# A change to a kernel

A Trainium2 kernel in raw Bass. Each change is traced through the code before it is run; then its result is given, and at the end why.

## The inputs

From the reference program:

~~~python
kernel_name = 'mk_gnn_preln_d4_gnn_r32_df30d0'
~~~

The reference program's inputs, by name, type and shape:

~~~text
x: float32 [3125, 64]
src: int32 [103125]
dst: int32 [103125]
edge_type_16: int32 [103125]
edge_weight: float32 [103125]
L0_gnn_W_key: float32 [64, 64]
L0_gnn_b_key: float32 [64]
L0_gnn_W_query: float32 [64, 64]
L0_gnn_b_query: float32 [64]
L0_gnn_W_value: float32 [64, 64]
L0_gnn_b_value: float32 [64]
L0_gnn_W_skip: float32 [64, 64]
L0_gnn_b_skip: float32 [64]
L1_gnn_W1_l: float32 [64, 128]
L1_gnn_b1: float32 [128]
L1_gnn_W1_r: float32 [64, 128]
L1_gnn_W2_l: float32 [128, 64]
L1_gnn_b2: float32 [64]
L1_gnn_W2_r: float32 [128, 64]
L2_gnn_weight: float32 [16, 64, 64]
~~~

## The kernel

This version passes the check below. Parts that the changes do not touch are left out, as marked.

~~~python
from contextlib import ExitStack
import concourse.bass as bass
from concourse import mybir
N = 3125
D = 64
HID = 128
E = 103125
R = 16
P = 128
BLOCKS = -(-N // P)
FULL_BLOCKS = N // P
TAIL = N - FULL_BLOCKS * P
NPAD = BLOCKS * P
GROUP = 8
SLOTS = 3
TILES = -(-E // (P * GROUP * SLOTS)) * GROUP * SLOTS
ITERS = TILES // (GROUP * SLOTS)
CHUNKS = -(-TILES // P)
COLS = CHUNKS * P
WINDOW = 2 * P
WINDOWS = (BLOCKS + 1) // 2
BANK = 512
ACC_BANKS = 4
CNT0 = 2 * WINDOWS * D
PER_BANK = BANK // P
TCHUNKS = -(-BLOCKS // PER_BANK)
EPS = 1e-5
PASSES = 7
FAR = 4096.0
STRIPE = 16
STRIPES = P // STRIPE
ALL_STRIPES = BLOCKS * STRIPES
CAP = 6
PAIRS = STRIPE * BLOCKS
RING = 5
ROUNDS = BLOCKS // RING
PACE = 2
LATE = ITERS // PACE
EARLY = BLOCKS - LATE
assert 0 < EARLY <= ITERS - BLOCKS and LATE * PACE == ITERS
def build(nc, x, src, dst, etype, weight, w_key, b_key, w_query, b_query, w_value, b_value,
# ... lines 42 to 46 left out
    ALU = mybir.AluOpType
    ACT = mybir.ActivationFunctionType
    AX = mybir.AxisListType
    ctx = ExitStack()
    with ctx:
        def sb(name, shape, dt=f32):
            return ctx.enter_context(nc.sbuf_tensor(name, shape, dt))
        def sem(name):
            return ctx.enter_context(nc.semaphore(name))
        def dram(name, shape, dt=f32):
            return nc.dram_tensor(name, shape, dt, kind="Internal").ap()
# ... lines 58 to 71 left out
        block_row = sb("block_row", [1, COLS], i32)
# ... lines 73 to 79 left out
        ones = sb("ones", [P, P])
# ... lines 81 to 88 left out
        X = sb("X", [P, BLOCKS, D])
        H = sb("H", [P, BLOCKS, D])
        dev = sb("dev", [P, BLOCKS, D])
        sq = sb("sq", [P, BLOCKS, D])
# ... lines 93 to 96 left out
        std = sb("std", [P, BLOCKS])
        rstd = sb("rstd", [P, BLOCKS])
        degree = sb("degree", [P, BLOCKS])
        rdeg = sb("rdeg", [P, BLOCKS])
        agg = sb("agg", [P, BLOCKS, D])
        light = sq
        planes = sb("planes", [P, BLOCKS, 3, D], bf16)
        hT = sb("hT", [D + 1, NPAD])
        ROWS = SLOTS * GROUP * D
        DESK = BLOCKS * 4 * D
        desk = sb("desk", [P, DESK + 4 * ROWS])
        proj = desk[:, 0:DESK].rearrange("p (b n) -> p b n", b=BLOCKS)
        own = proj[:, :, 0:2 * D]
        rel_out = desk[:, 0:4 * R * D].rearrange("p (k n) -> p k n", k=4)
        hot = desk[:, 0:SLOTS * GROUP * WINDOW].rearrange("p (s j w) -> p s j w", s=SLOTS, w=WINDOW)
        rows = desk[:, DESK:DESK + ROWS].rearrange("p (s j d) -> p s j d", s=SLOTS, d=D)
# ... lines 113 to 117 left out
        A = 8 * COLS
        BELOW = ALL_STRIPES + 1
        below = [desk[:, A + k * BELOW * CHUNKS:A + (k + 1) * BELOW * CHUNKS].rearrange("p (g j) -> p g j", j=CHUNKS) for k in range(2)]
        A += 2 * BELOW * CHUNKS
        ends_row = desk[0:1, A:A + 2 * COLS].rearrange("a (k t) -> a k t", k=2)
# ... lines 123 to 126 left out
        assert A + 2 * BELOW <= DESK + 4 * ROWS
        high_i, first_i = (desk[:, k * COLS:(k + 1) * COLS].bitcast(i32) for k in range(2))
        high_f, first_f, left_f, left2_f = (desk[:, k * COLS:(k + 1) * COLS] for k in range(2, 6))
        w_half = [desk[:, (6 * COLS + k * COLS // 2):(6 * COLS + (k + 1) * COLS // 2)].bitcast(bf16) for k in range(3)]
        check_row = desk[0:1, 8 * COLS:9 * COLS]
        check2_row = desk[0:1, 9 * COLS:10 * COLS]
        SPAN = WINDOWS * WINDOW
        A = 0
        BUILD = CAP * PAIRS + CAP * 4 * P + NPAD // 2 + 2 * NPAD
        arena = sb("arena", [P, BUILD])
        dst_col = arena[:, 0:COLS]
        to_col = arena[:, COLS:2 * COLS]
        w_col = arena[:, 2 * COLS:3 * COLS]
# ... lines 140 to 144 left out
        A = CAP * PAIRS
# ... lines 146 to 152 left out
        count_ring = arena[:, 0:RING * NPAD // 2].bitcast(bf16).rearrange("p (s b n) -> p s b n", s=RING, n=P)
# ... lines 154 to 163 left out
        row_i = agg[0:1, :, :].rearrange("a b d -> a (b d)")[:, 0:COLS].bitcast(i32)
        acc = ctx.enter_context(nc.psum_tensor("acc", [P, ACC_BANKS * BANK], f32))
        work = ctx.enter_context(nc.psum_tensor("work", [P, 4, BANK], f32))
        acc_blocks = acc[:, 0:BLOCKS * D].rearrange("p (b d) -> p b d", d=D)
        light_bank = [acc[:, k * BANK:(k + 1) * BANK] for k in range(ACC_BANKS)] + [work[:, k, :] for k in range(TCHUNKS - ACC_BANKS)]
        dense_bank = [work[:, k, :] for k in range(4)] + [acc[:, 0:BANK]]
# ... lines 170 to 172 left out
        fields_ready = sem("fields_ready")
        ends_ready = sem("ends_ready")
        edge_turned = sem("edge_turned")
        edge_copied = sem("edge_copied")
        below_ready, below_summed = sem("below_ready"), sem("below_summed")
        ends_stored, ends_loaded = sem("ends_stored"), sem("ends_loaded")
        setup_done = sem("setup_done")
        var_ready, std_ready = sem("var_ready"), sem("std_ready")
        node_ready = sem("node_ready")
        turned = sem("turned")
        turned_copied = sem("turned_copied")
        product = sem("product")
        product_copied = sem("product_copied")
# ... lines 186 to 189 left out
        acc_free = sem("acc_free")
# ... lines 191 to 200 left out
        weighted0, weighted = sem("weighted0"), sem("weighted")
        stripe_sum, stripe_taken = sem("stripe_sum"), sem("stripe_taken")
        count_full, count_stored = sem("count_full"), sem("count_stored")
        source_full = sem("source_full")
        light_turned, light_taken = sem("light_turned"), sem("light_taken")
        light_full, light_stored = sem("light_full"), sem("light_stored")
        planes_ready = sem("planes_ready")
        count_in = [sem(f"count_in{s}") for s in range(RING)]
        dense_sum, dense_taken = sem("dense_sum"), sem("dense_taken")
        light_in = [sem(f"light_in{s}") for s in range(RING)]
        light_used = [sem(f"light_used{s}") for s in range(RING)]
        staged = sem("staged")
        light_sum, light_copied = sem("light_sum"), sem("light_copied")
# ... lines 214 to 218 left out
        TURNS = ITERS + 1
        EDGE_FIELDS = 4
        FIELD_BANKS = -(-CHUNKS // PER_BANK)
        EDGE_BANKS = EDGE_FIELDS * FIELD_BANKS
        FULL_CHUNKS = E // (P * P)
        MORE = (E - FULL_CHUNKS * P * P) // P
        REST = E - FULL_CHUNKS * P * P - MORE * P
        GATE_BANKS = -(-BLOCKS // 2)
        SAGE1_BANKS = TCHUNKS
        SAGE2_BANKS = -(-BLOCKS // 4)
        REL_BANKS = 2 * BLOCKS
        SHARE = {1: [(0, 1, 2), (3, 4, 5), (6, 7)],
                 PACE: [(0, 1), (2, 3), (4,), (5, 6), (7,), ()]}
        NEAR = {0: 0, 3: 1}
        COUNTS, WEIGHTS = 0, 1
        def schedule(eng, p, iteration):
            if p == 0:
                with eng.Fori(0, BLOCKS) as i:
                    iteration(i, COUNTS, i, 0, 1)
                with eng.Fori(BLOCKS, BLOCKS + EARLY) as i:
                    iteration(i, WEIGHTS, i - BLOCKS, 0, 1)
                if BLOCKS + EARLY < ITERS:
                    with eng.Fori(BLOCKS + EARLY, ITERS) as i:
                        iteration(i, None, None, 0, 1)
            else:
                with eng.Fori(0, LATE) as r:
                    for u in range(PACE):
                        iteration(r * PACE + u, WEIGHTS, r + EARLY, u, PACE)
        block = ctx.enter_context(nc.Block())
        @block.sync
        def _(sp):
# ... lines 250 to 260 left out
            sp.wait_ge(ends_stored, 16)
            sp.dma_start(ends_row.rearrange("a k t -> a (k t)"), ends_d.rearrange("(a k) j q -> a (k j q)", a=1)).then_inc(ends_loaded, 16)
            def by_block(tab):
                return tab.rearrange("(b p) d -> p b d", p=P)
# ... lines 265 to 270 left out
                def store_lights(begin, end):
                    with sp.Fori(begin, end) as b:
                        sp.wait_ge(light_full, b + 1)
                        sp.sem_inc(store_turn, 1)
                        sp.dma_start(light_d[bass.ds(b, 1), :, :].rearrange("a p n -> (a p) n"), light_strip).then_inc(light_stored, 16)
# ... lines 276 to 323 left out
        def _(pool):
# ... lines 325 to 340 left out
            def gather(to, tab, idx, done):
                pool.indirect_dma_start(to, None, tab, bass.IndirectOffsetOnAxis(ap=idx, axis=0)).then_inc(done, 16)
            def near(p):
                q = NEAR[p]
                with pool.Fori(0, ITERS) as i:
                    for s in range(SLOTS):
                        pool.wait_ge(idx_ready[s], i + (q * TURNS + 1))
                        pool.wait_ge(slot_open[s], i + (q * TURNS + 1))
                        pool.sem_inc(slot_taken, 1)
                        for j in range(GROUP):
                            if p == 0:
                                gather(qv_rows[:, s, j, :], qv_tab, idx_slot[:, s, j:j + 1], gathered[s])
                                gather(key_rows[:, s, j, :], key_tab, key_slot[:, s, j:j + 1], gathered[s])
                            else:
                                gather(rows[:, s, j, :], rel_tab, idx_slot[:, s, j:j + 1], gathered[s])
            def everywhere(p):
                tab = (qv_tab, node_tab[1], node_tab[2], rel_tab, node_tab[4], node_tab[5], node_tab[6])[p]
                if p not in (0, 3):
                    pool.wait_ge(node_tab_stored, 16 * (1, 2, 3, 4, 5)[p - 1 if p < 3 else p - 2])
                with pool.Fori(0, TILES) as t:
                    pool.wait_ge(all_idx, t + (p * TILES + 1))
                    pool.sem_inc(slot_taken, 1)
                    gather((qv_rows if p == 0 else rows)[:, 0, 0, :], tab, idx_slot[:, 0, 0:1], all_rows[p])
                    if p == 0:
                        gather(key_rows[:, 0, 0, :], key_tab, key_slot[:, 0, 0:1], all_rows[p])
# ... lines 366 to 379 left out
        def _(vec):
            n = 0
            def done(last):
                nonlocal n
                last.then_inc(vec_step, 1)
                n += 1
                vec.wait_ge(vec_step, n)
            vec.memset(hT[D:D + 1, :], 1.0).then_inc(row_const, 1)
            vec.memset(b2_sb[:, :], 0.0).then_inc(row_const, 1)
            vec.wait_ge(edges_in, 12 * 16)
            vec.tensor_copy(src_f, src_raw)
            vec.tensor_copy(rel_f, et_raw)
            done(vec.tensor_copy(dst_f, dst_raw))
            vec.scalar_tensor_tensor(rel_f, src_f, float(R), rel_f, ALU.mult, ALU.add).then_inc(fields_ready, 1)
            vec.tensor_reduce(tile_min[:, :], dst_f, AX.X, ALU.min)
            done(vec.scalar_tensor_tensor(real_f, dst_f, float(NPAD), dst_f, ALU.is_lt, ALU.mult))
            done(vec.tensor_reduce(row_max[:, :], real_f, AX.X, ALU.max))
            vec.tensor_tensor(tile_max[:, :], row_max[:, :], tile_min[:, :], ALU.max).then_inc(ends_ready, 1)
            vec.wait_ge(ends_ready, 1)
            vec.wait_ge(pool_const, 14)
            for k, end in enumerate((tile_max, tile_min)):
                vec.tensor_tensor(below[k], end[:, :].unsqueeze(1).to_broadcast([P, BELOW, CHUNKS]),
                                  stripe0[:, :].unsqueeze(2).to_broadcast([P, BELOW, CHUNKS]), ALU.is_lt).then_inc(vec_step, 1)
                n += 1
            vec.wait_ge(vec_step, n)
            for k in range(2):
                vec.tensor_reduce(n_below[:, k, :], below[k], AX.X, ALU.add).then_inc(below_ready, 1)
            m = 0
            for field in (dst_col, to_col, rel_col[:, :], w_col):
                for c in range(FIELD_BANKS):
                    vec.wait_ge(edge_turned, m + 1)
                    size = min(PER_BANK, CHUNKS - PER_BANK * c) * P
                    vec.tensor_copy(field[:, c * BANK:c * BANK + size], work[:, m % 3, 0:size]).then_inc(edge_copied, 1)
                    m += 1
            vec.wait_ge(edge_turned, m + 1)
            vec.tensor_copy(ends_t, work[0:CHUNKS, m % 3, 0:2 * P].rearrange("p (k q) -> p k q", k=2)).then_inc(edge_copied, 1)
            m += 1
            vec.wait_ge(edge_copied, m)
# ... lines 418 to 425 left out
                done(vec.tensor_copy(w_half[k], left))
                done(vec.tensor_copy(w_plane[k][:, :], w_half[k]))
                if k < 2:
                    rest = (left_f, left2_f)[k]
                    done(vec.tensor_tensor(rest, left, w_plane[k][:, :], ALU.subtract))
                    left = rest
            for c in range(2):
                vec.wait_ge(edge_turned, m + 1)
                vec.tensor_scalar(first_i[:, c * COLS // 2:(c + 1) * COLS // 2], work[:, m % 3, 0:COLS // 2],
                                  float(N - 1), None, ALU.min).then_inc(edge_copied, 1)
                m += 1
            vec.wait_ge(edge_copied, m)
            done(vec.tensor_scalar(high_i, first_i, 7, None, ALU.arith_shift_right))
            done(vec.tensor_copy(first_f, high_i))
            vec.scalar_tensor_tensor(dst_loc[:, :], first_f, -float(P), dst_col, ALU.mult, ALU.add)
            vec.wait_ge(ends_loaded, 16)
            done(vec.tensor_scalar(row_i[:, :], ends_row[:, 0, :], float(N - 1), None, ALU.min))
            done(vec.tensor_scalar(block_row[:, :], row_i[:, :], 7, None, ALU.arith_shift_right))
            vec.tensor_tensor(check_row[:, 0:COLS - 1], ends_row[:, 1, 0:COLS - 1], ends_row[:, 0, 1:COLS], ALU.subtract)
            done(vec.tensor_tensor(check2_row, ends_row[:, 1, :], ends_row[:, 0, :], ALU.subtract))
            done(vec.tensor_reduce(found[:, 0:1], check_row[:, 0:COLS - 1], AX.X, ALU.max))
            done(vec.tensor_scalar(check_row, check2_row, -float(P), None, ALU.add))
            done(vec.tensor_reduce(found[:, 1:2], check_row, AX.X, ALU.max))
            vec.tensor_scalar(check_row, ends_row[:, 0, :], float(NPAD), None, ALU.is_lt)
            done(vec.tensor_scalar(check2_row, check2_row, 1.0, None, ALU.is_lt))
            done(vec.tensor_tensor(check_row, check_row, check2_row, ALU.mult))
            done(vec.tensor_reduce(found[:, 2:3], check_row, AX.X, ALU.max))
            vec.wait_ge(below_summed, 1)
            sums = work[0:1, 3, 0:2 * BELOW].rearrange("a (k g) -> a k g", k=2)
            done(vec.tensor_copy(n_below[0:1, :, :], sums))
            vec.tensor_copy(first_tile[:, :], n_below[0:1, 0, 0:ALL_STRIPES])
# ... lines 457 to 459 left out
            done(vec.tensor_reduce(worst[:, :], found[:, :], AX.X, ALU.max))
            vec.tensor_scalar(spread[:, :], worst[:, :], 0.0, None, ALU.is_gt).then_inc(setup_done, 1)
            vec.wait_ge(setup_done, 1)
            far = vec.value_load(spread[0:1, 0:1], min_val=0, max_val=1)
            wide = [P, BLOCKS, D]
            def layernorm(nth):
                done(vec.tensor_reduce(row_sum[:, :], X[:, :, :], AX.X, ALU.add))
                done(vec.tensor_scalar(mean[:, :], row_sum[:, :], 1.0 / D, None, ALU.mult))
                done(vec.tensor_tensor(dev[:, :, :], X[:, :, :], mean[:, :].unsqueeze(2).to_broadcast(wide), ALU.subtract))
                done(vec.tensor_tensor(sq[:, :, :], dev[:, :, :], dev[:, :, :], ALU.mult))
                done(vec.tensor_reduce(sq_sum[:, :], sq[:, :, :], AX.X, ALU.add))
                vec.tensor_scalar(var[:, :], sq_sum[:, :], 1.0 / D, EPS, ALU.mult, ALU.add).then_inc(var_ready, 1)
                vec.wait_ge(std_ready, nth)
                done(vec.reciprocal(rstd[:, :], std[:, :]))
                done(vec.tensor_tensor(dev[:, :, :], dev[:, :, :], rstd[:, :].unsqueeze(2).to_broadcast(wide), ALU.mult))
            def split(of):
                done(vec.tensor_copy(planes[:, :, 0, :], of))
                done(vec.tensor_tensor(dev[:, :, :], of, planes[:, :, 0, :], ALU.subtract))
                done(vec.tensor_copy(planes[:, :, 1, :], dev[:, :, :]))
                done(vec.tensor_tensor(sq[:, :, :], dev[:, :, :], planes[:, :, 1, :], ALU.subtract))
                vec.tensor_copy(planes[:, :, 2, :], sq[:, :, :]).then_inc(planes_ready, 1)
            def build_stripe(kind, b, k):
                g = b * STRIPES + k
                step = kind * ALL_STRIPES + k + 1
                t = vec.value_load(first_tile[0:1, bass.ds(g, 1)], min_val=0, max_val=COLS - CAP)
                vec.wait_ge(stripe_sum, b * STRIPES + step)
                vec.tensor_scalar(rel_pair[:, k % 2, :], pair_col[:, bass.ds(t, CAP)], pair0[:, bass.ds(g, 1)], None,
                                  ALU.subtract).then_inc(rel_ready, 1)
                for c in range(CAP):
                    last = vec.tensor_scalar(low_hot[:, k % 2, c, 0, :], iota_h[:, 0:P], low_col[:, bass.ds(t + c, 1)], None, ALU.is_equal)
                last.then_inc(low_ready, 1)
                vec.wait_ge(rel_ready, b * STRIPES + step)
                for c in range(CAP):
                    last = vec.tensor_scalar(pair_hot[:, k % 2, c, :], iota_h[:, :], rel_pair[:, k % 2, c:c + 1], None, ALU.is_equal)
                last.then_inc(build_hot[k % 2], 1)
                if kind == WEIGHTS:
                    vec.wait_ge(low_ready, b * STRIPES + step)
                    vec.tensor_tensor(low_hot[:, k % 2, :, 1, :], low_hot[:, k % 2, :, 0, :],
                                      w_plane[0][:, bass.ds(t, CAP)].unsqueeze(2).to_broadcast([P, CAP, P]), ALU.mult).then_inc(weighted0, 1)
            def near(p):
                q = NEAR[p]
                idx = rel_col if p == 3 else src_col
                ROWS16 = 16 * GROUP * (2 if p == 0 else 1)
                before = q * 2 * ITERS * 16 * GROUP
                def indices(s, t):
                    if p == 0:
                        vec.tensor_copy(key_slot[:, s, :], key_col[:, bass.ds(t, GROUP)])
                    vec.tensor_copy(idx_slot[:, s, :], idx[:, bass.ds(t, GROUP)]).then_inc(idx_ready[s], 1)
                def iteration(i, kind, b, u, pace):
                    for s in range(SLOTS):
                        vec.wait_ge(slot_open[s], i + (q * TURNS + 1))
                        for j in range(GROUP):
                            t = i * (SLOTS * GROUP) + (s * GROUP + j)
                            last = vec.tensor_scalar(hot[:, s, j, :], iota_w[:, :], dst_loc[:, bass.ds(t, 1)], None, ALU.is_equal)
                        if p:
                            last.then_inc(hot_ready[s], 1)
                        vec.wait_ge(gathered[s], i * ROWS16 + (before + ROWS16))
                        indices(s, i * (SLOTS * GROUP) + (SLOTS * GROUP + s * GROUP))
                        if p == 0:
                            vec.tensor_tensor(key_rows[:, s, :, :], key_rows[:, s, :, :],
                                              qv_rows[:, s, :, 0:D], ALU.add).then_inc(gate_in[s], 1)
                        if kind is not None:
                            for k in SHARE[pace][u * SLOTS + s]:
                                build_stripe(kind, b, k)
                        if p == 0:
                            vec.wait_ge(gate_out[s], i + 1)
                            vec.tensor_tensor(rows[:, s, :, :], key_rows[:, s, :, :],
                                              qv_rows[:, s, :, D:2 * D], ALU.mult).then_inc(hot_ready[s], 1)
                for s in range(SLOTS):
                    indices(s, s * GROUP)
                schedule(vec, p, iteration)
            def everywhere(p):
                idx = rel_col if p == 3 else key_col if p >= 4 else src_col
                to = to_col if p >= 4 else dst_col
                with vec.Fori(0, TILES) as t:
                    vec.wait_ge(all_open, t + (p * (TILES + 1) + 1))
                    if p == 0:
                        vec.tensor_copy(key_slot[:, 0, 0:1], key_col[:, bass.ds(t, 1)])
                    vec.tensor_copy(idx_slot[:, 0, 0:1], idx[:, bass.ds(t, 1)]).then_inc(all_idx, 1)
                    last = vec.tensor_scalar(wide_hot, iota_f, to[:, bass.ds(t, 1)],
                                             w_col[:, bass.ds(t, 1)] if p >= 4 else 1.0, ALU.is_equal, ALU.mult)
                    if p:
                        last.then_inc(all_hot, 1)
                    if p == 0:
                        vec.wait_ge(all_rows[p], t * 32 + 32)
                        vec.tensor_tensor(key_rows[:, 0, 0, :], key_rows[:, 0, 0, :],
                                          qv_rows[:, 0, 0, 0:D], ALU.add).then_inc(all_gate_in, 1)
                        vec.wait_ge(all_gate_out, t + 1)
                        vec.tensor_tensor(rows[:, 0, 0, :], key_rows[:, 0, 0, :],
                                          qv_rows[:, 0, 0, D:2 * D], ALU.mult).then_inc(all_hot, 1)
            def means(d):
                with vec.If(far == 0):
                    with vec.Fori(0, ROUNDS) as r:
                        for s in range(RING):
                            vec.wait_ge(dense_sum, r * RING + (d * BLOCKS + s + 1 + RING))
                            vec.tensor_reduce(agg[:, bass.ds(r * RING + s, 1), :].rearrange("p a f -> p (a f)"),
                                              dense_bank[s][:, 0:3 * D].rearrange("p (k f) -> p f k", k=3),
                                              AX.X, ALU.add).then_inc(dense_taken, 1)
                    vec.wait_ge(dense_taken, (d + 1) * BLOCKS + RING)
                    vec.tensor_tensor(agg[:, :, :], agg[:, :, :], rdeg[:, :].unsqueeze(2).to_broadcast(wide), ALU.mult).then_inc(acc_free, 1)
                with vec.Else():
                    everywhere(1 + d)
                    vec.wait_ge(acc_ready, 2 + d)
                    vec.tensor_tensor(agg[:, :, :], acc_blocks, rdeg[:, :].unsqueeze(2).to_broadcast(wide), ALU.mult).then_inc(acc_free, 1)
            vec.wait_ge(x_in, 32)
            layernorm(1)
            vec.tensor_scalar(H[:, :, :], dev[:, :, :], 0.0, None, ALU.max).then_inc(node_ready, 1)
            vec.wait_ge(product_copied, GATE_BANKS)
            done(vec.tensor_tensor(X[:, :, :], X[:, :, :], proj[:, :, 3 * D:4 * D], ALU.add))
            vec.wait_ge(table_stored, 32)
            with vec.If(far == 0):
                near(0)
            with vec.Else():
                everywhere(0)
            vec.sem_inc(dense_taken, RING)
            vec.wait_ge(acc_ready, 1)
            vec.tensor_scalar(degree[:, :], acc[:, CNT0:CNT0 + BLOCKS], 1.0, None, ALU.max)
            done(vec.tensor_tensor(X[:, :, :], X[:, :, :], acc_blocks, ALU.add))
            vec.reciprocal(rdeg[:, :], degree[:, :]).then_inc(acc_free, 1)
            vec.wait_ge(acc_free, 1)
            layernorm(2)
            vec.wait_ge(turned, TCHUNKS)
            vec.tensor_scalar(H[:, :, :], dev[:, :, :], 0.0, None, ALU.max).then_inc(node_ready, 1)
            vec.wait_ge(node_ready, 2)
            vec.sem_inc(node_tab_ready, 1)
# ... lines 585 to 588 left out
            split(own[:, :, 0:D])
            vec.wait_ge(turned, 3 * TCHUNKS)
            means(1)
            vec.wait_ge(acc_free, 3)
            done(vec.tensor_tensor(agg[:, :, :], agg[:, :, :], own[:, :, D:2 * D], ALU.add))
            vec.sem_inc(proj_taken, 1)
            done(vec.scalar_tensor_tensor(X[:, :, :], agg[:, :, :], 0.0, X[:, :, :], ALU.max, ALU.add))
            layernorm(3)
            vec.tensor_scalar(H[:, :, :], dev[:, :, :], 0.0, None, ALU.max).then_inc(node_ready, 1)
            for k in range(4):
                vec.wait_ge(rel_stored[k], 16 * len(range(k, BLOCKS, 4)))
# ... lines 600 to 605 left out
            layernorm(4)
            vec.wait_ge(turned, 4 * TCHUNKS)
            done(vec.tensor_scalar(H[:, :, :], dev[:, :, :], 0.0, None, ALU.max))
            vec.sem_inc(node_tab_ready, 1)
            vec.tensor_copy(light[:, :, :], H[:, :, :]).then_inc(acc_free, 1)
            vec.wait_ge(acc_free, 4)
            for d in range(3):
                with vec.If(far == 0):
# ... lines 614 to 629 left out
        def _(act):
# ... lines 631 to 647 left out
            def root(nth):
                act.wait_ge(var_ready, nth)
                act.activation(std[:, :], var[:, :], ACT.Sqrt).then_inc(std_ready, 1)
            def take_turned(nth, to):
                for c in range(TCHUNKS):
                    size = min(PER_BANK, BLOCKS - PER_BANK * c) * P
                    act.wait_ge(turned, nth * TCHUNKS + c + 1)
                    act.activation(to[0:D, c * BANK:c * BANK + size], work[0:D, c % 4, 0:size], ACT.Copy).then_inc(turned_copied, 1)
            def take_stripe(kind, b, k):
                if kind == COUNTS and k == 0:
                    act.wait_ge(count_stored, b * 16 + 16)
                act.wait_ge(stripe_sum, b * STRIPES + (kind * ALL_STRIPES + k + 3))
                strip = (count_strip, source_strip)[kind]
                act.activation(strip[:, :, k * STRIPE:(k + 1) * STRIPE], work[:, k % 2, 0:PAIRS].rearrange("p (n b) -> p b n", n=STRIPE),
                               ACT.Copy).then_inc(stripe_taken, 1)
            def weight_stripe(b, k):
                t = act.value_load(first_tile[0:1, bass.ds(b * STRIPES + k, 1)], min_val=0, max_val=COLS - CAP)
                act.wait_ge(low_ready, b * STRIPES + (ALL_STRIPES + k + 1))
                for c in range(CAP):
                    for m in range(1, 3):
                        last = act.activation(low_hot[:, k % 2, c, 1 + m, :], low_hot[:, k % 2, c, 0, :], ACT.Copy,
                                              scale=w_plane[m][:, bass.ds(t + c, 1)])
                last.then_inc(weighted, 1)
            def take_block(kind, b):
                take_stripe(kind, b, STRIPES - 1)
                act.wait_ge(stripe_taken, b * STRIPES + (kind * ALL_STRIPES + STRIPES + 2))
                if kind == COUNTS:
                    act.sem_inc(count_full, 1)
                    return
                act.sem_inc(source_full, 1)
                act.wait_ge(light_stored, b * 16 + 16)
                for c in range(TCHUNKS):
                    size = min(PER_BANK, BLOCKS - PER_BANK * c) * P
                    act.wait_ge(light_turned, b * TCHUNKS + (c + 1))
                    act.activation(light_strip[:, c * BANK:c * BANK + size], work[:, 2 + c % 2, 0:size], ACT.Copy).then_inc(light_taken, 1)
                act.wait_ge(light_taken, b * TCHUNKS + (TCHUNKS + 1))
                act.sem_inc(light_full, 1)
            def near(p):
                def iteration(i, kind, b, u, pace):
                    for s in range(SLOTS):
                        if p == 0:
                            act.wait_ge(gate_in[s], i + 1)
                            act.activation(key_rows[:, s, :, :], key_rows[:, s, :, :], ACT.Sigmoid).then_inc(gate_out[s], 1)
                        if kind is not None:
                            for k in SHARE[pace][u * SLOTS + s]:
                                if kind == WEIGHTS:
                                    weight_stripe(b, k)
                                if k:
                                    take_stripe(kind, b, k - 1)
                    if kind is not None and u == pace - 1:
                        take_block(kind, b)
                schedule(act, p, iteration)
            root(1)
            take_turned(0, hT)
            for c in range(GATE_BANKS):
                k = min(2, BLOCKS - 2 * c)
                act.wait_ge(product, c + 1)
# ... lines 705 to 744 left out
            with act.If(far == 0):
                for d in range(3):
                    act.wait_ge(acc_free, 4 + d)
                    cur = H if d == 0 else agg
                    with act.Fori(0, ROUNDS) as r:
                        for s in range(RING):
                            act.wait_ge(light_used[s], r + (d * ROUNDS + 1))
                            act.activation(stage[:, s, :], cur[:, bass.ds(r * RING + s, 1), :].rearrange("p a f -> p (a f)"), ACT.Copy).then_inc(staged, 1)
                    act.wait_ge(light_sum, d + 1)
                    for c in range(ACC_BANKS, TCHUNKS):
# ... lines 755 to 757 left out
        def _(pe):
# ... lines 759 to 762 left out
            for field in (dst_f, src_f, rel_f, w_raw):
                for c in range(FIELD_BANKS):
                    if m >= 3:
                        pe.wait_ge(edge_copied, m - 2)
                    for j in range(min(PER_BANK, CHUNKS - PER_BANK * c)):
                        last = pe.transpose(work[:, m % 3, j * P:(j + 1) * P], field[:, PER_BANK * c + j, :], ident[:, :])
                    last.then_inc(edge_turned, 1)
                    m += 1
                if m == 2 * FIELD_BANKS:
                    pe.wait_ge(below_ready, 2)
                    pe.matmul(work[0:1, 3, 0:2 * BELOW], ones[:, 0:1], n_below.rearrange("p k g -> p (k g)"), start=True, stop=True).then_inc(below_summed, 1)
            pe.wait_ge(edge_copied, m - 2)
            pe.wait_ge(ends_ready, 1)
            pe.transpose(work[0:CHUNKS, m % 3, 0:P], tile_min[:, :], ident[:, :])
            pe.transpose(work[0:CHUNKS, m % 3, P:2 * P], tile_max[:, :], ident[:, :]).then_inc(edge_turned, 1)
            m += 1
            pe.wait_ge(ends_loaded, 16)
            for c in range(2):
                pe.wait_ge(edge_copied, m - 2)
                pe.matmul(work[:, m % 3, 0:COLS // 2], ones[0:1, :], ends_row[:, 0, c * COLS // 2:(c + 1) * COLS // 2], start=True, stop=True).then_inc(edge_turned, 1)
                m += 1
            pe.wait_ge(edge_copied, m)
            pe.wait_ge(setup_done, 1)
            far = pe.value_load(spread[0:1, 0:1], min_val=0, max_val=1)
            def turn(nth, of):
                for c in range(TCHUNKS):
                    if c >= 4:
                        pe.wait_ge(turned_copied, nth * TCHUNKS + c - 3)
                    for j in range(min(PER_BANK, BLOCKS - PER_BANK * c)):
                        last = pe.transpose(work[0:D, c % 4, j * P:(j + 1) * P], of[:, PER_BANK * c + j, :], ident[:, :])
                    last.then_inc(turned, 1)
            def add(lhs, rhs, at):
                return pe.matmul(acc[:, at], lhs, rhs, start=False, stop=True, skip_group_check=True)
            def zero():
                for k in range(ACC_BANKS):
                    last = pe.matmul(acc[:, k * BANK:(k + 1) * BANK], zeros[:, 0:P], zeros[:, :], start=True, stop=True, skip_group_check=True)
                return last
            def finish():
                add(zeros[:, 0:P], zeros[:, 0:1], slice(ACC_BANKS * BANK - 1, ACC_BANKS * BANK)).then_inc(acc_ready, 1)
            def build_stripe(kind, b, k):
                pe.wait_ge(build_hot[k % 2], b * (STRIPES // 2) + (kind * ALL_STRIPES // 2 + k // 2 + 1))
                pe.wait_ge(stripe_taken, b * STRIPES + (kind * ALL_STRIPES + k + 1))
                planes_of = (0,)
                if kind == WEIGHTS:
                    pe.wait_ge(weighted0, b * STRIPES + (k + 1))
                    pe.wait_ge(weighted, b * STRIPES + (k + 1))
                    planes_of = (1, 2, 3)
                for c in range(CAP):
                    for m in planes_of:
                        last = pe.matmul(work[:, k % 2, 0:PAIRS], low_hot[:, k % 2, c, m, :], pair_hot[:, k % 2, c, :],
                                         start=c == 0 and m == planes_of[0], stop=c == CAP - 1 and m == planes_of[-1])
                last.then_inc(stripe_sum, 1)
            def turn_block(b, chunks):
                for c in chunks:
                    if c != 1:
                        pe.wait_ge(light_taken, b * TCHUNKS + max(c, 1))
                    for j in range(min(PER_BANK, BLOCKS - PER_BANK * c)):
                        last = pe.transpose(work[:, 2 + c % 2, j * P:(j + 1) * P], source_strip[:, PER_BANK * c + j, :], ident[:, :])
                    last.then_inc(light_turned, 1)
            def near(p):
                q = NEAR[p]
                zero().then_inc(slot_open[0], 1)
                for s in range(1, SLOTS):
                    pe.sem_inc(slot_open[s], 1)
                def iteration(i, kind, b, u, pace):
                    for s in range(SLOTS):
                        if kind is not None:
                            for k in SHARE[pace][u * SLOTS + s]:
                                build_stripe(kind, b, k)
                        pe.wait_ge(hot_ready[s], i + (q * ITERS + 1))
                        if p:
                            pe.wait_ge(gathered[s], i * (16 * GROUP) + (2 * ITERS + 1) * 16 * GROUP)
                        for j in range(GROUP):
                            t = i * (SLOTS * GROUP) + (s * GROUP + j)
                            to = pe.value_load(block_row[0:1, bass.ds(t, 1)], min_val=0, max_val=BLOCKS - 1)
                            for h in range(2):
                                lhs = hot[:, s, j, h * P:(h + 1) * P]
                                last = add(lhs, rows[:, s, j, :], bass.ds(to * D + h * D, D))
                                if p == 0:
                                    last = add(lhs, ones[:, 0:1], bass.ds(to + (CNT0 + h), 1))
                        last.then_inc(slot_open[s], 1)
                    if kind == WEIGHTS and u == pace - 1:
                        pe.wait_ge(source_full, b + 1)
                        turn_block(b, range(TCHUNKS))
                if p == 0:
                    pe.sem_inc(stripe_sum, 2)
                    pe.sem_inc(dense_sum, RING)
                else:
                    for s in range(RING):
                        pe.sem_inc(light_used[s], 1)
                schedule(pe, p, iteration)
                pe.wait_ge(light_taken, (EARLY if p == 0 else BLOCKS) * TCHUNKS + 1)
                finish()
            def everywhere(p):
                zero().then_inc(all_open, 1)
                with pe.Fori(0, TILES) as t:
                    pe.wait_ge(all_hot, t + (p * TILES + 1))
                    if p:
                        pe.wait_ge(all_rows[p], t * 16 + 16)
                    for b in range(2 * WINDOWS):
                        lhs = wide_hot[:, b * P:(b + 1) * P]
                        last = add(lhs, rows[:, 0, 0, :], slice(b * D, (b + 1) * D))
                        if p == 0:
                            last = add(lhs, ones[:, 0:1], slice(CNT0 + b, CNT0 + b + 1))
                    last.then_inc(all_open, 1)
                finish()
            def counts(d):
                pe.wait_ge(planes_ready, d + 1)
                with pe.Fori(0, ROUNDS) as r:
                    for s in range(RING):
                        pe.wait_ge(count_in[s], r * 16 + (d * ROUNDS * 16 + 16))
                        pe.wait_ge(dense_taken, r * RING + (d * BLOCKS + s + 1))
                        for h in range(BLOCKS):
                            last = pe.matmul(dense_bank[s][:, 0:3 * D], count_ring[:, s, h, :],
                                             planes[:, h, :, :].rearrange("p k f -> p (k f)"), start=h == 0, stop=h == BLOCKS - 1)
                        last.then_inc(dense_sum, 1)
                finish()
            def lights(d):
                for bank in light_bank:
                    pe.matmul(bank, zeros[:, 0:P], zeros[:, :], start=True, stop=True, skip_group_check=True)
                with pe.Fori(0, ROUNDS) as r:
                    for s in range(RING):
                        pe.wait_ge(light_in[s], r * 16 + (d * ROUNDS * 16 + 16))
                        pe.wait_ge(staged, r * RING + (d * BLOCKS + s + 1))
                        for c in range(TCHUNKS):
                            size = min(BANK, NPAD - BANK * c)
                            last = pe.matmul(light_bank[c][0:D, 0:size], stage[:, s, :], light_ring[s][:, c * BANK:c * BANK + size],
                                             start=False, stop=True, skip_group_check=True)
                        last.then_inc(light_used[s], 1)
                pe.matmul(light_bank[-1][0:D, BANK - 1:BANK], zeros[:, 0:D], zeros[:, 0:1], start=False, stop=True,
                          skip_group_check=True).then_inc(light_sum, 1)
                pe.wait_ge(light_copied, (d + 1) * TCHUNKS)
                for b in range(BLOCKS):
                    pe.transpose(acc[:, b * D:(b + 1) * D], hT[0:D, b * P:(b + 1) * P], ident[0:D, 0:D])
                finish()
            pe.wait_ge(weights_in, 15 * 16)
            pe.wait_ge(node_ready, 1)
            turn(0, H)
            pe.wait_ge(turned_copied, TCHUNKS)
            for c in range(GATE_BANKS):
                if c >= 4:
# ... lines 904 to 970 left out
_INS = ['x', 'src', 'dst', 'edge_type_16', 'edge_weight', 'L0_gnn_W_key', 'L0_gnn_b_key', 'L0_gnn_W_query', 'L0_gnn_b_query',
        'L0_gnn_W_value', 'L0_gnn_b_value', 'L0_gnn_W_skip', 'L0_gnn_b_skip', 'L1_gnn_W1_l', 'L1_gnn_b1', 'L1_gnn_W1_r',
        'L1_gnn_W2_l', 'L1_gnn_b2', 'L1_gnn_W2_r', 'L2_gnn_weight']
def kernel(**inputs):
# ... lines 975 to 980 left out
    for name in _INS:
        a = _np.ascontiguousarray(inputs[name])
        arrays[f"in_{name}_dram"] = a
        args.append(nc.dram_tensor(f"in_{name}_dram", a.shape, _mybir.dt.from_np(a.dtype), kind="ExternalInput").ap())
    args.append(nc.dram_tensor("out_0_dram", (N, D), _mybir.dt.float32, kind="ExternalOutput").ap())
# ... lines 986 to 989 left out
~~~

## The check

Each version is built for the chip and then run in the instruction-level simulator with its race detector on. The run must end, and the outputs must be finite and agree with the reference within bounds. A version can fail by a data race, a semaphore race, a deadlock, NaN or inf, wrong values, a read of memory that it has not written, or a refusal by the build. The simulator fills memory that was never written with NaN and refuses most reads of bytes that still belong to an earlier tile.

## Change 1, to the kernel above

~~~diff
--- before.py
+++ after.py
@@ -100,7 +100,8 @@
         rdeg = sb("rdeg", [P, BLOCKS])
         agg = sb("agg", [P, BLOCKS, D])
         light = sq
-        planes = sb("planes", [P, BLOCKS, 3, D], bf16)
+        planes = sb("planes", [P, BLOCKS, 3 * D + 2], bf16)
+        plane = [planes[:, :, k * D:(k + 1) * D] for k in range(3)]
         hT = sb("hT", [D + 1, NPAD])
         ROWS = SLOTS * GROUP * D
         DESK = BLOCKS * 4 * D
@@ -130,6 +131,7 @@
         w_half = [desk[:, (6 * COLS + k * COLS // 2):(6 * COLS + (k + 1) * COLS // 2)].bitcast(bf16) for k in range(3)]
         check_row = desk[0:1, 8 * COLS:9 * COLS]
         check2_row = desk[0:1, 9 * COLS:10 * COLS]
+        group_row = desk[0:1, 10 * COLS:11 * COLS]
         SPAN = WINDOWS * WINDOW
         A = 0
         BUILD = CAP * PAIRS + CAP * 4 * P + NPAD // 2 + 2 * NPAD
@@ -176,6 +178,7 @@
         edge_copied = sem("edge_copied")
         below_ready, below_summed = sem("below_ready"), sem("below_summed")
         ends_stored, ends_loaded = sem("ends_stored"), sem("ends_loaded")
+        group_ready = sem("group_ready")
         setup_done = sem("setup_done")
         var_ready, std_ready = sem("var_ready"), sem("std_ready")
         node_ready = sem("node_ready")
@@ -204,6 +207,7 @@
         source_full = sem("source_full")
         light_turned, light_taken = sem("light_turned"), sem("light_taken")
         light_full, light_stored = sem("light_full"), sem("light_stored")
+        inverted = sem("inverted")
         planes_ready = sem("planes_ready")
         count_in = [sem(f"count_in{s}") for s in range(RING)]
         dense_sum, dense_taken = sem("dense_sum"), sem("dense_taken")
@@ -227,7 +231,7 @@
         SAGE1_BANKS = TCHUNKS
         SAGE2_BANKS = -(-BLOCKS // 4)
         REL_BANKS = 2 * BLOCKS
-        SHARE = {1: [(0, 1, 2), (3, 4, 5), (6, 7)],
+        SHARE = {1: [(0, 1, 2, 3), (4, 5, 6, 7), ()],
                  PACE: [(0, 1), (2, 3), (4,), (5, 6), (7,), ()]}
         NEAR = {0: 0, 3: 1}
         COUNTS, WEIGHTS = 0, 1
@@ -385,6 +389,7 @@
                 n += 1
                 vec.wait_ge(vec_step, n)
             vec.memset(hT[D:D + 1, :], 1.0).then_inc(row_const, 1)
+            vec.memset(planes[:, :, 3 * D:], 1.0)
             vec.memset(b2_sb[:, :], 0.0).then_inc(row_const, 1)
             vec.wait_ge(edges_in, 12 * 16)
             vec.tensor_copy(src_f, src_raw)
@@ -429,6 +434,9 @@
                     rest = (left_f, left2_f)[k]
                     done(vec.tensor_tensor(rest, left, w_plane[k][:, :], ALU.subtract))
                     left = rest
+            vec.wait_ge(ends_loaded, 16)
+            vec.tensor_copy(group_row.rearrange("a (g j) -> a g j", j=GROUP),
+                            ends_row[:, 0, :].rearrange("a (g j) -> a g j", j=GROUP)[:, :, 0:1].to_broadcast([1, COLS // GROUP, GROUP])).then_inc(group_ready, 1)
             for c in range(2):
                 vec.wait_ge(edge_turned, m + 1)
                 vec.tensor_scalar(first_i[:, c * COLS // 2:(c + 1) * COLS // 2], work[:, m % 3, 0:COLS // 2],
@@ -438,16 +446,17 @@
             done(vec.tensor_scalar(high_i, first_i, 7, None, ALU.arith_shift_right))
             done(vec.tensor_copy(first_f, high_i))
             vec.scalar_tensor_tensor(dst_loc[:, :], first_f, -float(P), dst_col, ALU.mult, ALU.add)
-            vec.wait_ge(ends_loaded, 16)
-            done(vec.tensor_scalar(row_i[:, :], ends_row[:, 0, :], float(N - 1), None, ALU.min))
+            done(vec.tensor_scalar(row_i[:, :], group_row, float(N - 1), None, ALU.min))
             done(vec.tensor_scalar(block_row[:, :], row_i[:, :], 7, None, ALU.arith_shift_right))
             vec.tensor_tensor(check_row[:, 0:COLS - 1], ends_row[:, 1, 0:COLS - 1], ends_row[:, 0, 1:COLS], ALU.subtract)
-            done(vec.tensor_tensor(check2_row, ends_row[:, 1, :], ends_row[:, 0, :], ALU.subtract))
+            done(vec.tensor_scalar(check2_row, ends_row[:, 0, :], float(NPAD), None, ALU.is_lt))
             done(vec.tensor_reduce(found[:, 0:1], check_row[:, 0:COLS - 1], AX.X, ALU.max))
-            done(vec.tensor_scalar(check_row, check2_row, -float(P), None, ALU.add))
+            done(vec.tensor_tensor(check_row, ends_row[:, 1, :], group_row, ALU.subtract))
+            done(vec.tensor_tensor(check_row, check_row, check2_row, ALU.mult))
+            done(vec.tensor_scalar(check_row, check_row, -float(P), None, ALU.add))
             done(vec.tensor_reduce(found[:, 1:2], check_row, AX.X, ALU.max))
-            vec.tensor_scalar(check_row, ends_row[:, 0, :], float(NPAD), None, ALU.is_lt)
-            done(vec.tensor_scalar(check2_row, check2_row, 1.0, None, ALU.is_lt))
+            done(vec.tensor_tensor(check_row, ends_row[:, 1, :], ends_row[:, 0, :], ALU.subtract))
+            done(vec.tensor_scalar(check_row, check_row, 1.0, None, ALU.is_lt))
             done(vec.tensor_tensor(check_row, check_row, check2_row, ALU.mult))
             done(vec.tensor_reduce(found[:, 2:3], check_row, AX.X, ALU.max))
             vec.wait_ge(below_summed, 1)
@@ -473,11 +482,11 @@
                 done(vec.reciprocal(rstd[:, :], std[:, :]))
                 done(vec.tensor_tensor(dev[:, :, :], dev[:, :, :], rstd[:, :].unsqueeze(2).to_broadcast(wide), ALU.mult))
             def split(of):
-                done(vec.tensor_copy(planes[:, :, 0, :], of))
-                done(vec.tensor_tensor(dev[:, :, :], of, planes[:, :, 0, :], ALU.subtract))
-                done(vec.tensor_copy(planes[:, :, 1, :], dev[:, :, :]))
-                done(vec.tensor_tensor(sq[:, :, :], dev[:, :, :], planes[:, :, 1, :], ALU.subtract))
-                vec.tensor_copy(planes[:, :, 2, :], sq[:, :, :]).then_inc(planes_ready, 1)
+                done(vec.tensor_copy(plane[0], of))
+                done(vec.tensor_tensor(dev[:, :, :], of, plane[0], ALU.subtract))
+                done(vec.tensor_copy(plane[1], dev[:, :, :]))
+                done(vec.tensor_tensor(sq[:, :, :], dev[:, :, :], plane[1], ALU.subtract))
+                vec.tensor_copy(plane[2], sq[:, :, :]).then_inc(planes_ready, 1)
             def build_stripe(kind, b, k):
                 g = b * STRIPES + k
                 step = kind * ALL_STRIPES + k + 1
@@ -547,19 +556,30 @@
                         vec.wait_ge(all_gate_out, t + 1)
                         vec.tensor_tensor(rows[:, 0, 0, :], key_rows[:, 0, 0, :],
                                           qv_rows[:, 0, 0, D:2 * D], ALU.mult).then_inc(all_hot, 1)
+            def invert():
+                vec.tensor_scalar(degree[:, :], degree[:, :], 1.0, None, ALU.max).then_inc(inverted, 1)
+                vec.wait_ge(inverted, 1)
+                vec.reciprocal(rdeg[:, :], degree[:, :]).then_inc(inverted, 1)
+                vec.wait_ge(inverted, 2)
             def means(d):
                 with vec.If(far == 0):
                     with vec.Fori(0, ROUNDS) as r:
                         for s in range(RING):
                             vec.wait_ge(dense_sum, r * RING + (d * BLOCKS + s + 1 + RING))
+                            if d == 0:
+                                vec.tensor_copy(degree[:, bass.ds(r * RING + s, 1)], dense_bank[s][:, 3 * D:3 * D + 1])
                             vec.tensor_reduce(agg[:, bass.ds(r * RING + s, 1), :].rearrange("p a f -> p (a f)"),
                                               dense_bank[s][:, 0:3 * D].rearrange("p (k f) -> p f k", k=3),
                                               AX.X, ALU.add).then_inc(dense_taken, 1)
                     vec.wait_ge(dense_taken, (d + 1) * BLOCKS + RING)
+                    if d == 0:
+                        invert()
                     vec.tensor_tensor(agg[:, :, :], agg[:, :, :], rdeg[:, :].unsqueeze(2).to_broadcast(wide), ALU.mult).then_inc(acc_free, 1)
                 with vec.Else():
                     everywhere(1 + d)
                     vec.wait_ge(acc_ready, 2 + d)
+                    if d == 0:
+                        invert()
                     vec.tensor_tensor(agg[:, :, :], acc_blocks, rdeg[:, :].unsqueeze(2).to_broadcast(wide), ALU.mult).then_inc(acc_free, 1)
             vec.wait_ge(x_in, 32)
             layernorm(1)
@@ -573,9 +593,8 @@
                 everywhere(0)
             vec.sem_inc(dense_taken, RING)
             vec.wait_ge(acc_ready, 1)
-            vec.tensor_scalar(degree[:, :], acc[:, CNT0:CNT0 + BLOCKS], 1.0, None, ALU.max)
-            done(vec.tensor_tensor(X[:, :, :], X[:, :, :], acc_blocks, ALU.add))
-            vec.reciprocal(rdeg[:, :], degree[:, :]).then_inc(acc_free, 1)
+            vec.tensor_copy(degree[:, :], acc[:, CNT0:CNT0 + BLOCKS])
+            vec.tensor_tensor(X[:, :, :], X[:, :, :], acc_blocks, ALU.add).then_inc(acc_free, 1)
             vec.wait_ge(acc_free, 1)
             layernorm(2)
             vec.wait_ge(turned, TCHUNKS)
@@ -685,6 +704,8 @@
             def near(p):
                 def iteration(i, kind, b, u, pace):
                     for s in range(SLOTS):
+                        if kind is not None and u * SLOTS + s == pace * SLOTS - 1:
+                            take_block(kind, b)
                         if p == 0:
                             act.wait_ge(gate_in[s], i + 1)
                             act.activation(key_rows[:, s, :, :], key_rows[:, s, :, :], ACT.Sigmoid).then_inc(gate_out[s], 1)
@@ -694,8 +715,6 @@
                                     weight_stripe(b, k)
                                 if k:
                                     take_stripe(kind, b, k - 1)
-                    if kind is not None and u == pace - 1:
-                        take_block(kind, b)
                 schedule(act, p, iteration)
             root(1)
             take_turned(0, hT)
@@ -776,10 +795,10 @@
             pe.transpose(work[0:CHUNKS, m % 3, 0:P], tile_min[:, :], ident[:, :])
             pe.transpose(work[0:CHUNKS, m % 3, P:2 * P], tile_max[:, :], ident[:, :]).then_inc(edge_turned, 1)
             m += 1
-            pe.wait_ge(ends_loaded, 16)
+            pe.wait_ge(group_ready, 1)
             for c in range(2):
                 pe.wait_ge(edge_copied, m - 2)
-                pe.matmul(work[:, m % 3, 0:COLS // 2], ones[0:1, :], ends_row[:, 0, c * COLS // 2:(c + 1) * COLS // 2], start=True, stop=True).then_inc(edge_turned, 1)
+                pe.matmul(work[:, m % 3, 0:COLS // 2], ones[0:1, :], group_row[:, c * COLS // 2:(c + 1) * COLS // 2], start=True, stop=True).then_inc(edge_turned, 1)
                 m += 1
             pe.wait_ge(edge_copied, m)
             pe.wait_ge(setup_done, 1)
@@ -812,8 +831,9 @@
                         last = pe.matmul(work[:, k % 2, 0:PAIRS], low_hot[:, k % 2, c, m, :], pair_hot[:, k % 2, c, :],
                                          start=c == 0 and m == planes_of[0], stop=c == CAP - 1 and m == planes_of[-1])
                 last.then_inc(stripe_sum, 1)
-            def turn_block(b, chunks):
-                for c in chunks:
+            def turn_block(b):
+                pe.wait_ge(source_full, b + 1)
+                for c in range(TCHUNKS):
                     if c != 1:
                         pe.wait_ge(light_taken, b * TCHUNKS + max(c, 1))
                     for j in range(min(PER_BANK, BLOCKS - PER_BANK * c)):
@@ -829,21 +849,16 @@
                         if kind is not None:
                             for k in SHARE[pace][u * SLOTS + s]:
                                 build_stripe(kind, b, k)
+                        if kind == WEIGHTS and u * SLOTS + s == pace * SLOTS - 1:
+                            turn_block(b)
                         pe.wait_ge(hot_ready[s], i + (q * ITERS + 1))
                         if p:
                             pe.wait_ge(gathered[s], i * (16 * GROUP) + (2 * ITERS + 1) * 16 * GROUP)
+                        b0 = pe.value_load(block_row[0:1, bass.ds(i * (SLOTS * GROUP) + s * GROUP, 1)], min_val=0, max_val=BLOCKS - 1)
                         for j in range(GROUP):
-                            t = i * (SLOTS * GROUP) + (s * GROUP + j)
-                            to = pe.value_load(block_row[0:1, bass.ds(t, 1)], min_val=0, max_val=BLOCKS - 1)
                             for h in range(2):
-                                lhs = hot[:, s, j, h * P:(h + 1) * P]
-                                last = add(lhs, rows[:, s, j, :], bass.ds(to * D + h * D, D))
-                                if p == 0:
-                                    last = add(lhs, ones[:, 0:1], bass.ds(to + (CNT0 + h), 1))
+                                last = add(hot[:, s, j, h * P:(h + 1) * P], rows[:, s, j, :], bass.ds(b0 * D + h * D, D))
                         last.then_inc(slot_open[s], 1)
-                    if kind == WEIGHTS and u == pace - 1:
-                        pe.wait_ge(source_full, b + 1)
-                        turn_block(b, range(TCHUNKS))
                 if p == 0:
                     pe.sem_inc(stripe_sum, 2)
                     pe.sem_inc(dense_sum, RING)
@@ -868,13 +883,13 @@
                 finish()
             def counts(d):
                 pe.wait_ge(planes_ready, d + 1)
+                COLUMNS = 3 * D + (1 if d == 0 else 0)
                 with pe.Fori(0, ROUNDS) as r:
                     for s in range(RING):
                         pe.wait_ge(count_in[s], r * 16 + (d * ROUNDS * 16 + 16))
                         pe.wait_ge(dense_taken, r * RING + (d * BLOCKS + s + 1))
                         for h in range(BLOCKS):
-                            last = pe.matmul(dense_bank[s][:, 0:3 * D], count_ring[:, s, h, :],
-                                             planes[:, h, :, :].rearrange("p k f -> p (k f)"), start=h == 0, stop=h == BLOCKS - 1)
+                            last = pe.matmul(dense_bank[s][:, 0:COLUMNS], count_ring[:, s, h, :], planes[:, h, 0:COLUMNS], start=h == 0, stop=h == BLOCKS - 1)
                         last.then_inc(dense_sum, 1)
                 finish()
             def lights(d):
~~~

### Trace

1. Hunks in order.
- `planes` becomes `[P, 25, 194]` bf16, with `plane[k]` views.
- `group_row` is added at `desk[0:1, 8960:9856]`.
- Semaphores `group_ready` and `inverted` are added.
- `SHARE[1]` becomes `(0..3), (4..7), ()`.
- A memset of 1.0 is added on planes columns 192:194.
- The vector engine gains a broadcast copy into `group_row`; `row_i` and the check reduced into `found[1]` now use `group_row`.
- `split` uses `plane`.
- `invert()` replaces the early reciprocal; `means(0)` copies PSUM column 192 into `degree`; `acc_free` moves to the X add.
- On ACT, `take_block` moves to the start of the last slot.
- On PE, the setup matmuls read `group_row`, `turn_block` moves before the `hot_ready` wait, there is one `value_load` per group, and the count matmuls in `near` go.
- `counts(0)` uses 193 columns.

2. Constants: BLOCKS=25, TILES=816, ITERS=34, CHUNKS=7, COLS=896, CNT0=1664, TCHUNKS=7, EARLY=8, LATE=17, BELOW=201, DESK=6400, ROWS=1536.

3. Does `group_row` overlap live data? `below` spans 7168 to 9982, so `group_row` lies over `below[1]` (8575 to 9982). `ends_row` begins at 9982 and `check2_row` ends at 8960. The readers of `below[1]` are the `tensor_reduce` instructions that increment `below_ready`. PE executes `pe.wait_ge(below_ready, 2)` at m=4 and only then raises later `edge_turned` values. The vector engine has waited for those before the copy, so the reuse is ordered. `w_half` ends at 6720. Later gathers into the row buffers start after the checks, because the indices they need come from the vector stream after setup. The field views in some left-out lines are not visible, so they are not judged.

4. Could the earlier `vec.wait_ge(ends_loaded, 16)` deadlock? The DMA waits for `ends_stored`, which needs `ends_t`, and the vector engine copied that at m=8 and waited on it with `edge_copied`. The old PE waited on `ends_loaded` before the two matmuls that the vector loop needs, so the dependency already existed. The chain is now load, copy, `group_ready`, matmul, `edge_turned`, vector. It has no cycle. The later vector reads of `group_row` follow `edge_turned`, which carries the copy's completion through PE, so the same-engine read after write is covered.

5. Shapes of the copy: the output is `[1,112,8]` and the input is `[1,112,1]` broadcast to that. Entries 8g to 8g+7 all hold tile 8g's minimum. The matmul moves 448 fp32 columns, within one bank.

6. Do the tiles still land in the right accumulator columns? `dst_loc` subtracts 128 times the group's block, and PE reads `block_row` at `i*24 + s*8`, whose last index is 33*24+16=808. Both come from the same `group_row`. The new check refuses tile max minus group minimum above 128; with the offset in the block at most 127, the location is at most 255, inside the 256-wide window. For b0=24 the columns are 1536:1600 and 1600:1664, below CNT0. Each 64-wide slice stays in one bank.

7. Padding tiles: a tile whose minimum is at least 3200 gives `check2_row` 0, so its difference becomes 0 and then -128. Tiles past the real edges do not force the far path. A fully padded group is clamped to 3124, block 24. A mixed group keeps its first real tile's block, and by the valid test a padding destination is at least 3200; 3200-3072=128 would lie inside the window if the padding were that small. The exact fill is in left-out lines. The old code subtracted the same block 24 for padded tiles, so it needed the fill outside 3072 to 3327; with a group base of 23 or 24 the window ends at 3200 or 3328, no further. The question closes for either base.

8. Check arithmetic: `check2_row` is finished with `done` before the product. `check_row` is reduced into `found[0]` with `done` before it is overwritten, and each in-place step has a `done`. The last test recomputes max minus min, then is_lt, then multiplies by the valid flag: the same value as before.

9. Stripe order with `SHARE[1]`, p=0. Slot 0: the vector engine raises `gate_in[0]` before building, so ACT does the sigmoid first.
- Vector builds 0 and 1; build 2 needs `stripe_sum` 3, which is the initial 2 plus stripe 0.
- PE sums 0 and 1; stripe 2 needs stripe 0 taken.
- ACT at k=1 takes stripe 0, at k=2 takes 1, at k=3 takes 2. At k=2 in the weights phase it first needs `low_ready` from build 2, which only needs stripe 0 summed.

Thus 0, 1, 2, 3 proceed. The vector engine then takes `gate_out[0]`, already raised, and PE passes `hot_ready[0]`.

10. Slot 1: stripe 4 needs stripe 2 taken (done in slot 0). Stripe 5 needs stripe 3, which ACT takes at k=4 after build 4, itself needing only stripe 2's sum. Stripe 7 needs stripe 5, taken at k=6. ACT ends with 6 taken.

11. Slot 2: ACT's `take_block` takes stripe 7, which PE summed in slot 1 before its `hot_ready[1]` wait. In the weights phase it raises `source_full`; PE reaches `turn_block` after slot 1, whose `hot_ready[1]` needs only the earlier sigmoid. Transposes and `light_taken` alternate: chunk 2 waits for b*7+2, the initial 1 plus chunk 0. ACT then waits `gate_in[2]`, which the vector engine raises without help, and does the sigmoid; PE meanwhile waits `hot_ready[2]`. Had `turn_block` stayed after that wait there would be a cycle, but it was moved before it. No hang follows.

12. Does the next block overwrite `source_strip` too soon? `take_block` ends with the `light_taken` wait, after PE's transposes. For pace 2 the last slot is index 5, with stripe 7 in index 4, so all eight stripes precede it; iteration 33 (r=16, u=1) ends block 24. `light_taken` after p=0 is 8*7+1=57, as PE waits.

13. Degree: with the near counts gone, `acc[:, 1664:1689]` still holds zeros from `zero()`, so the copy reads written memory. It is overwritten in `means(0)`. Column 192 of dense bank s is the sum over 25 blocks of counts times 1.0, which is the number of incoming edges. On the far path `everywhere(0)` still adds `ones` at CNT0, and `invert()` sits in the Else too. `rdeg` is therefore written in both branches before its first printed use.

14. Is the new PSUM read released safely? The degree copy stands before the `tensor_reduce` that raises `dense_taken`. The Trainium skill's PSUM page states that the VectorE queue is strict FIFO, so that completion follows the copy. The final wait `dense_taken >= 30` covers all columns before `invert()`, whose two steps are separated by waits 1 and 2.

15. Operands: 193 fp32 outputs fit one 512-column bank; the skill's PSUM page allows up to 512. The moving slice `planes[:, h, 0:193]` is unit step with a 388-byte row. `split` never writes columns 192:194, and the memset precedes `planes_ready` through many vector waits. SBUF grows by 100 bytes per partition; the total cannot be formed.

16. `acc_free`: the old increment came on the reciprocal after the X add; the new one comes on the X add, which follows the degree copy out of acc. The count stays 1, and `layernorm(2)` follows the wait. `vec_step` counts are kept by `done` itself and remain consistent.

17. Weighing: no ordering or value fault was found. The riskiest new access is the read of `dense_bank[s][:, 192:193]`, closed by the following reduce's `.then_inc(dense_taken, 1)`; next is the moved `take_block`, closed by `turn_block(b)` standing before the `hot_ready` wait. The remaining risk is in left-out views of `planes` or `desk`. The forecast is a pass.

Verdict before the run: it passes the check (chance of passing: 86 in 100).

### Result

The version passed the check.

## Why change 1 passed

A near version deadlocked:

~~~text
DeadlockException: Deadlock detected!
simulate(): machine quiescent with 17 timeline(s) still parked — deadlock:
  core 0 I-184: parked on SemWait { wait: SyncWait { sync_type: semaphore, id: 173, ant_name: Some("dense_sum"), wait_mode: sem_ge_reg, wait_value: None, wait_reg: Some("SP_tmp_181") }, receive_overhead_ns: 0 }
  core 0 I-2883: parked on SemWait { wait: SyncWait { sync_type: semaphore, id: 105, ant_name: Some("vec_step"), wait_mode: sem_ge_imm, wait_value: Some(59), wait_reg: None }, receive_overhead_ns: 7 }
[cut]
~~~

From that version to this one:

~~~diff
--- before.py
+++ after.py
@@ -208,4 +208,5 @@
         light_turned, light_taken = sem("light_turned"), sem("light_taken")
         light_full, light_stored = sem("light_full"), sem("light_stored")
+        inverted = sem("inverted")
         planes_ready = sem("planes_ready")
         count_in = [sem(f"count_in{s}") for s in range(RING)]
@@ -557,6 +558,8 @@
                                           qv_rows[:, 0, 0, D:2 * D], ALU.mult).then_inc(all_hot, 1)
             def invert():
-                done(vec.tensor_scalar(degree[:, :], degree[:, :], 1.0, None, ALU.max))
-                done(vec.reciprocal(rdeg[:, :], degree[:, :]))
+                vec.tensor_scalar(degree[:, :], degree[:, :], 1.0, None, ALU.max).then_inc(inverted, 1)
+                vec.wait_ge(inverted, 1)
+                vec.reciprocal(rdeg[:, :], degree[:, :]).then_inc(inverted, 1)
+                vec.wait_ge(inverted, 2)
             def means(d):
                 with vec.If(far == 0):
~~~

The easiest place to break was `invert()`, which is traced inside `vec.If(far == 0)` and again inside `vec.Else()`. The helper `done` raises the Python counter `n` for each emitted instruction, in both arms, while a run executes only one arm.

The near version used `done` twice in `invert()`. Tracing therefore added four to `n`, but a run raised `vec_step` only twice there. If the Else arm runs, its own waits ask too much. If the If arm runs, the first `vec_step` wait after the block does.

The message shows an instruction parked on `vec_step` with `sem_ge_imm` 59. It does not name the arm or source line; that the printed code raises `dense_sum` only on the near path makes a wait after the If arm likely. The parked `dense_sum` wait with `SP_tmp_181` is likely downstream: the vector engine feeds the later work.

The passing version has its own semaphore: `.then_inc(inverted, 1)`, `vec.wait_ge(inverted, 1)`, and then `vec.wait_ge(inverted, 2)`. Whichever arm runs supplies exactly the counts that it waits for, and `n` is untouched. The deciding rule comes from the code of `done`, and the message confirms it.

On a chip. No chip run of this version is shown, and a pass in the simulator leaves that open.

The trace in hindsight. No step weighed the two-arm count. Step 14 closed it only in passing, with "separated by waits 1 and 2".

Step 16 concludes rightly, but its reason, "kept by `done` itself", does not carry it. `done` counts emissions in both arms; the counts stay level because `invert()` no longer calls it.

Step 7 is false: "needed the fill outside 3072 to 3327". Fill from 3200 lands in columns 1600:1664, and `acc_blocks` reads 0:1600.

Step 11 is false: "raises without help". The vector engine first waits on `slot_open[2]` and `gathered[2]`. Its "needs only the earlier sigmoid" is false too: the vector engine builds stripes 4 to 7, which wait on `stripe_sum`, before it raises `hot_ready[1]`.

Step 14 draws completion order from strict FIFO; the skill page states the FIFO queue, but not that order of completion for VectorE. Steps 3 and 7 touch left-out lines; the `stripe_taken` and `light_taken` seeds in steps 9 to 12 are also unprinted.

The pass settles the moved `take_block` and `group_row` in the simulator.

To carry over. When a helper that bumps a trace-time counter and waits on it is called inside both arms of a runtime If/Else, compare the counter's total over both arms with the increments of the one arm that runs. A semaphore of its own keeps them equal if its wait values are fixed per arm, each arm supplies exactly the counts that it waits for, nothing else raises it, and the block runs only once.
